# A change to a kernel

A Trainium2 kernel in raw Bass. Each change is traced through the code before it is run; then its result is given, and at the end why.

## The inputs

From the reference program:

~~~python
kernel_name = 'mk_gnn_ffn_d1_gnn_r8_116ae7'
~~~

The reference program's inputs, by name, type and shape:

~~~text
x: float32 [6250, 256]
src: int32 [100000]
dst: int32 [100000]
edge_attr_3: float32 [100000, 3]
L0_gnn_W: float32 [256, 256]
L0_gnn_a_src: float32 [8, 32]
L0_gnn_a_dst: float32 [8, 32]
L0_gnn_edge_W: float32 [256, 3]
L0_gnn_edge_b: float32 [256]
L0_gnn_bias: float32 [256]
L0_ffn_Wr: float32 [256, 8]
L0_ffn_br: float32 [8]
L0_ffn_ln_g: float32 [8, 256]
L0_ffn_ln_b: float32 [8, 256]
L0_ffn_W1: float32 [8, 256, 1024]
L0_ffn_b1: float32 [8, 1024]
L0_ffn_W2: float32 [8, 1024, 256]
L0_ffn_b2: float32 [8, 256]
~~~

## The kernel

This version passes the check below. Parts that the changes do not touch are left out, as marked.

~~~python
from contextlib import ExitStack
import concourse.bass as bass
from concourse import mybir
F32 = mybir.dt.float32
I32 = mybir.dt.int32
ALU = mybir.AluOpType
ACT = mybir.ActivationFunctionType
AX = mybir.AxisListType
ds = bass.ds
P = 128
N, IN, H, D, EF, E = 6250, 256, 8, 32, 3, 100000
X, HID, TOPK = 8, 1024, 2
HD = H * D
KH = IN // P
HW = H * (D + 1)
HS = HD + H
J = -(-N // P)
NP = J * P
GT = 7
GROUPS = J // GT
U = 2
UE = U * P
CS = 8
CT = CS * U
SLOTS = -(-(-(-E // UE) + J - 1) // CS) * CS
PAIRS = SLOTS - J + 1
T = PAIRS * U
NCH = SLOTS // CS
EP = T * P
R = 8
SG = -(-SLOTS // P)
TS = SLOTS * U
HALVES = 2 * NCH
RING, RENC, HJ, OH, OT = 18, 5, 4, 4, 3
# ... lines 35 to 41 stand in the diff
LN_EPS = 1e-5
BIG = 1.5e38
assert GROUPS * GT == J and SLOTS % CS == 0 and RING % 2 == 0
H_AT = 0
W1_AT = 0
W1_WORDS = KH * X * HID
W2_AT = W1_AT + W1_WORDS
W2_WORDS = HID // P * X * IN
ACC_AT = W2_AT + W2_WORDS
ACC_WORDS = J * HS
B1_AT = ACC_AT
B1_WORDS = X * HID
REST_AT = ACC_AT + ACC_WORDS
ARENA = REST_AT + 2720
LOGITS_AT = ARENA - J * X
EX_AT = B1_AT + B1_WORDS
W2_EARLY = 2
XB = 3
XB_AT = W2_AT + W2_EARLY * (HID // P) * IN
class Chip:
    pass
def semaphores(nc, ctx, *names):
    return [ctx.enter_context(nc.semaphore(n)) for n in names]
def merge_stats(nc, dve, st, mv, turn, merged, var_made):
    nc.vector.tensor_tensor(mv[:, 0, :], st[:, :, 1], st[:, :, 4], ALU.add).then_inc(merged, 1)
    nc.vector.tensor_tensor(mv[:, 1, :], st[:, :, 1], st[:, :, 4], ALU.subtract).then_inc(merged, 1)
    nc.vector.tensor_tensor(mv[:, 2, :], st[:, :, 2], st[:, :, 5], ALU.add).then_inc(merged, 1)
    dve.wait_ge(merged, turn * 4 + 2)
    nc.vector.tensor_tensor(mv[:, 1, :], mv[:, 1, :], mv[:, 1, :], ALU.mult).then_inc(merged, 1)
    nc.vector.tensor_scalar(mv[:, 4, :], mv[:, 0, :], 0.5, None, ALU.mult)
    dve.wait_ge(merged, turn * 4 + 4)
    nc.vector.scalar_tensor_tensor(mv[:, 3, :], mv[:, 1, :], IN / 4.0, mv[:, 2, :], ALU.mult, ALU.add).then_inc(var_made, 1)
def prepare(nc, c, d):
    with ExitStack() as ctx:
        (consts_made, zeros_made, w_loaded, small_loaded, hi_loaded, hi_tile_made, hi_row_made, val_in_psum, below_made, counted,
         t_capped, j_made, t_made, t_stored, t_loaded, wa_made, wa_copied, stats, merged, var_made, sd_made, rs_made, xn_made,
         xT_made, xT_copied, h_made, h_copied, rows_stored, zeros_stored, tiles_gathered, rel_made, src_made, turned,
         turned_back, lists_stored, derived, links_made, prev_loaded, ends_same,
         ends_made, rel_stored) = semaphores(
            nc, ctx, "p_consts", "p_zeros", "p_w", "p_small", "p_hi", "p_hitile", "p_hirow", "p_val", "p_below", "p_counted",
# ... lines 82 to 85 left out
        x_loaded = semaphores(nc, ctx, *[f"p_x{i}" for i in range(GROUPS)])
        class Region:
            def __init__(self, start, end):
                self.at, self.end = start, end
            def take(self, n, rows=slice(0, P)):
                self.at += n
                assert self.at <= self.end
                return c.arena[rows, self.at - n:self.at]
        work, lists = Region(H_AT + J * HS, ACC_AT), Region(ACC_AT, REST_AT)
        row = slice(0, 1)
        h_all = c.h_all
        x_all = work.take(J * IN)
        w_nat = work.take(KH * IN).rearrange("p (k i) -> p k i", k=KH)
# ... lines 99 to 102 left out
        slot_id, t_col, t_col_i, j_col, j_col_i = (work.take(SG) for _ in range(5))
# ... lines 104 to 106 left out
        xn = work.take(GT * IN).rearrange("p (k i) -> p k i", k=GT)
        xT = work.take(3 * IN).rearrange("p (b i) -> p b i", b=3)
        hi_row, hi_tile, iota_t, val_row = (work.take(PAIRS, row) for _ in range(4))
        p_int, p_by32, p_by8 = (work.take(1) for _ in range(3))
        p_by32_f, p_by8_f, p_low = (work.take(1) for _ in range(3))
        bo_row, low_row = work.take(2 * 32), work.take(P)
        dst_rows, src_rows, rel, src_f, ea_rows = (lists.take(SG * n).rearrange("p (g e) -> p g e", g=SG) for n in (UE, UE, UE, UE, (EF + 1) * UE))
        link = lists.take(SG * UE)
# ... lines 115 to 119 left out
        ps = c.psum
        XT, HB, VAL, WA = 0, 3, 6, 7
# ... lines 122 to 125 left out
        def _(pool):
            ia = dict(allow_small_or_imprecise_dtypes=True)
            pool.iota(c.iota_row[:, :], [[1, P]], base=0, channel_multiplier=0, **ia).then_inc(consts_made, 1)
            pool.iota(c.iota_p[:, :], [[0, 1]], base=0, channel_multiplier=1, **ia).then_inc(consts_made, 1)
            pool.memset(eps[:, :], LN_EPS).then_inc(consts_made, 1)
            pool.memset(c.ones[:, :], 1.0).then_inc(consts_made, 1)
# ... lines 132 to 137 left out
            for g in range(SG):
                for rows, table in ((dst_rows, dst_pairs), (src_rows, src_pairs), (ea_rows, ea_pairs)):
                    rows = rows[:, g, :] if rows is ea_rows else rows[:, g, :].bitcast(I32)
# ... lines 141 to 143 left out
        def _(sp):
            with nc.allow_non_contiguous_dma(reason="last target of each edge pair"):
                sp.dma_start(hi_row.bitcast(I32), dst_pairs.rearrange("s e -> e s")[UE - 1:UE, :]).then_inc(hi_loaded, 16)
            for i in range(GROUPS):
                sp.dma_start(x_all[:, i * GT * IN:(i + 1) * GT * IN].rearrange("p (k i) -> p k i", k=GT), d.x[i * GT * P:(i + 1) * GT * P, :].rearrange("(k p) i -> p k i", p=P)
                             ).then_inc(x_loaded[i], 16)
# ... lines 150 to 159 left out
            def tables(i):
                sp.wait_ge(h_copied, i * GT + (GT + 2))
                sp.dma_start(d.h_tab[ds(i * (GT * P), GT * P), :].rearrange("(k p) n -> p k n", p=P),
                             h_all[:, ds(i * (GT * HS), GT * HS)].rearrange("p (k n) -> p k n", k=GT)).then_inc(rows_stored, 16)
# ... lines 164 to 187 left out
        def _(act):
            act.sem_inc(h_copied, 2)
# ... lines 190 to 201 left out
            def deviation(i):
                act.wait_ge(var_made, i + 1)
                nc.scalar.activation(sd, mv[:, 3, :], ACT.Sqrt, bias=eps[:, :], scale=1.0 / IN).then_inc(sd_made, 1)
            def take_xT(i, k):
                act.wait_ge(xT_made, i * GT + (k + 1))
                act.wait_ge(h_made, i * GT + (k + 1))
                nc.scalar.copy(xT[:, bank(k), :], ps[:, XT + bank(k), 0:IN]).then_inc(xT_copied, 1)
            def take_h(i, k):
                act.wait_ge(h_made, i * GT + (k + 3))
                nc.scalar.copy(h_all[:, ds((i * GT + k) * HS, HS)], ps[:, HB + bank(k), 0:HS]).then_inc(h_copied, 1)
# ... lines 212 to 225 left out
        def _(pe):
            pe.sem_inc(h_made, 2)
# ... lines 228 to 240 left out
            def turn(i, k):
                pe.wait_ge(xn_made, i * GT + (k + 1))
                pe.wait_ge(xT_copied, i * GT + (k + 1))
                for m in range(KH):
                    last = nc.tensor.transpose(ps[:, XT + bank(k), m * P:(m + 1) * P], xn[:, k, m * P:(m + 1) * P], c.ident[:, :])
                last.then_inc(xT_made, 1)
            def project(i, k):
                pe.wait_ge(xT_copied, i * GT + (k + 3))
# ... lines 249 to 273 left out
        def _(dve):
            dve.sem_inc(xT_copied, 2)
# ... lines 276 to 279 left out
            nc.vector.tensor_scalar(c.ident[:, :], c.iota_row[:, :], c.iota_p[:, :], None, ALU.is_equal).then_inc(c.consts_ready, 1)
            nc.vector.tensor_scalar(c.tri[:, :], c.iota_row[:, :], c.iota_p[:, :], None, ALU.is_gt).then_inc(c.consts_ready, 1)
# ... lines 282 to 286 left out
            nc.vector.tensor_tensor(val_row, hi_tile.bitcast(I32), iota_t, ALU.add).then_inc(hi_row_made, 1)
# ... lines 288 to 292 left out
            nc.vector.scalar_tensor_tensor(p_low, p_by8_f, -float(H), c.iota_p[:, :], ALU.mult, ALU.add).then_inc(derived, 1)
# ... lines 294 to 297 left out
            def statistics(i):
                for k in range(GT):
                    nc.vector.bn_stats(st[:, k, :], x_all[:, ds((i * GT + k) * IN, IN)]).then_inc(stats, 1)
# ... lines 301 to 305 left out
            def normalise(i, k):
                nc.vector.tensor_scalar(xn[:, k, :], x_all[:, ds((i * GT + k) * IN, IN)], mv[:, 4, k:k + 1],
                                        rs[:, k:k + 1], ALU.subtract, ALU.mult).then_inc(xn_made, 1)
            dve.wait_ge(x_loaded[0], 16)
# ... lines 310 to 312 left out
            def next_group(i):
                statistics(i + 1)
                for k in range(GT):
                    dve.wait_ge(xT_made, i * GT + (k + 1))
# ... lines 317 to 319 left out
            dve.wait_ge(x_loaded[1], 16)
            next_group(0)
            dve.wait_ge(val_in_psum, 1)
            for g in range(SG):
# ... lines 324 to 328 left out
                nc.vector.tensor_reduce(t_col[:, g:g + 1], below, AX.X, ALU.add).then_inc(counted, 1)
# ... lines 330 to 335 left out
            nc.vector.tensor_scalar(j_col_i.bitcast(I32), j_col, float(HS), None, ALU.mult).then_inc(t_made, 1)
            nc.vector.tensor_scalar(j_col, j_col, float(P), None, ALU.mult).then_inc(j_made, 1)
            for i in range(2, GROUPS):
                dve.wait_ge(x_loaded[i], 16)
# ... lines 340 to 343 left out
            nc.vector.tensor_tensor(rel, dst_rows.bitcast(I32), j_col.unsqueeze(2).to_broadcast([P, SG, UE]), ALU.subtract).then_inc(rel_made, 1)
# ... lines 345 to 348 left out
            nc.vector.tensor_tensor(links[:, :, 1:P], tiles[:, :, 1:P], tiles[:, :, 0:P - 1], ALU.is_equal).then_inc(links_made, 1)
# ... lines 350 to 361 left out
            nc.vector.tensor_scalar(links[:, :, 1:P], links[:, :, 1:P], -0.5, 2 * BIG, ALU.add, ALU.mult).then_inc(links_made, 1)
            nc.vector.memset(links[:, :, 0:1], -BIG).then_inc(links_made, 1)
            for q in range(1, 4):
                nc.vector.tensor_tensor(ends[:, :, q], rel[:, :, (0, 0, P - 1, P)[q]], rel[:, :, (0, P - 1, P, UE - 1)[q]], ALU.is_equal).then_inc(ends_same, 1)
            dve.wait_ge(prev_loaded, 16)
            nc.vector.tensor_tensor(ends[:, :, 0], prev, rel[:, :, 0], ALU.is_equal).then_inc(ends_same, 1)
            dve.wait_ge(ends_same, 4)
            nc.vector.tensor_scalar(ends, ends, -0.5, 2 * BIG, ALU.add, ALU.mult).then_inc(ends_made, 1)
            dve.wait_ge(turned_back, 4)
def load_words(nc, row, engine):
    _, values = nc.values_load_multi_w_load_instructions(
# ... lines 373 to 375 left out
def edges(nc, c, d):
    with ExitStack() as ctx:
        (hd_done, enc_done, red_done, agg_done, back_done, turned, chained, spread, factored, flipped) = semaphores(
            nc, ctx, "g_hd", "g_enc", "g_red", "g_agg", "g_back", "g_turned", "g_chained", "g_spread", "g_factored", "g_flipped")
        (hj_made, relu_done, square_made, oh_made, red_taken, leaky_made, factor_made, exp_made, ex_made, first_kept) = semaphores(
            nc, ctx, "g_hj", "g_relu", "g_square", "g_oh", "g_redtaken", "g_leaky", "g_factor", "g_exp", "g_ex", "g_first")
        (oht_made, prod_made, msg_made, acc_made, alpha_made, scanned, ends_made, chain_scanned, fall_made,
         joined, shifted, diag_made, scale_made, rescaled, cleared) = semaphores(
            nc, ctx, "g_oht", "g_prod", "g_msg", "g_acc", "g_alpha", "g_scanned", "g_ends", "g_cscanned", "g_fall",
            "g_joined", "g_shifted", "g_diag", "g_scale", "g_rescaled", "g_cleared")
        gathered = semaphores(nc, ctx, *[f"g_gat{k}" for k in range(GATS)])
        rel_loaded = semaphores(nc, ctx, *[f"g_rel{b}" for b in range(OT)])
        ea_loaded = semaphores(nc, ctx, "g_ea0", "g_ea1")
# ... lines 389 to 391 left out
        at, end = H_AT + J * HS, ACC_AT
        def take(n, rows=slice(0, P)):
            nonlocal at
            at += n
            assert at <= end
            return c.arena[rows, at - n:at]
# ... lines 398 to 402 left out
        rows = take(RING * U * HS).rearrange("p (r k n) -> p r k n", r=RING, k=U)
        at, end = REST_AT, ARENA
# ... lines 405 to 409 left out
        scale = take(H)
        first = take(2)
# ... lines 412 to 416 left out
        ps = c.psum
# ... lines 418 to 429 left out
        def _(pool):
# ... lines 431 to 440 left out
        def _(sp):
# ... lines 442 to 481 left out
        def _(act):
# ... lines 483 to 548 left out
        def _(pe):
# ... lines 550 to 602 left out
            def factors(ch):
                pe.wait_ge(diag_made, ch + 1)
                nc.tensor.matmul(ps[:, SM, 0:H], c.ones[0:H, :], diag, start=True, stop=True).then_inc(factored, 1)
# ... lines 606 to 638 left out
        def _(dve):
            def select(half):
                dve.wait_ge(rel_loaded[half % OT], (half // OT + 1) * 16)
                nc.vector.tensor_scalar(oht[:, half % OT, :], oht[:, half % OT, :], c.iota_p[:, :], None, ALU.is_equal).then_inc(oht_made, 1)
            def product(s):
# ... lines 644 to 646 left out
                part = renc[:, g % RENC, x, :]
                nc.vector.scalar_tensor_tensor(part, part, c.a_dst[:, x:x + 1], ps[:, HDT + x, :], ALU.add, ALU.mult).then_inc(prod_made, 1)
            def message(a):
                if a % CS == 0:
                    dve.wait_ge(ex_made, a // CS + 1)
                part = rows[:, a % RING, :, :]
                nc.vector.tensor_tensor(part[:, :, 0:HD].rearrange("p k (h f) -> p k h f", h=H), part[:, :, 0:HD].rearrange("p k (h f) -> p k h f", h=H),
                                        part[:, :, HD:HS].unsqueeze(3).to_broadcast([P, U, H, D]), ALU.mult).then_inc(msg_made, 1)
            def take_sums(a, js):
# ... lines 656 to 661 left out
                nc.vector.tensor_tensor(a_j, a_j, ps[:, sums_bank(a), 0:HS], ALU.add).then_inc(acc_made, 1)
            def logits(ch):
# ... lines 664 to 673 left out
                nc.vector.scalar_tensor_tensor(alpha, alpha, 0.2, alpha, ALU.mult, ALU.max).then_inc(alpha_made, 1)
# ... lines 675 to 680 left out
            def tile_ends(ch):
# ... lines 682 to 684 left out
                nc.vector.tensor_tensor(by_tile.rearrange("p (t q) -> p t q", q=2), c.tile_mask[:, :].unsqueeze(2).to_broadcast([P, CT, 2]),
                                        ends.unsqueeze(1).to_broadcast([P, CT, 2]), ALU.mult).then_inc(ends_made, 1)
# ... lines 687 to 698 left out
            def shift(ch):
                dve.wait_ge(spread, ch + 1)
                nc.vector.tensor_tensor(picks.rearrange("p (q t) -> p q t", q=2), ps[:, SM, 0:2 * CT].rearrange("p (t q) -> p q t", q=2),
                                        c.tile_mask[:, :].unsqueeze(1).to_broadcast([P, 2, CT]), ALU.mult).then_inc(joined, 1)
                dve.wait_ge(joined, 2 * ch + 1)
                nc.vector.tensor_reduce(ends, picks.rearrange("p (q t) -> p q t", q=2), AX.X, ALU.add).then_inc(joined, 1)
# ... lines 705 to 707 left out
            def fall_factors(ch):
                dve.wait_ge(factor_made, ch + 1)
                eye = c.ident[0:H, 0:H]
                nc.vector.scalar_tensor_tensor(diag, eye, fall, eye, ALU.mult, ALU.subtract).then_inc(diag_made, 1)
            def node_scale(ch):
                dve.wait_ge(factored, ch + 1)
                dve.wait_ge(first_kept, ch + 1)
                nc.vector.tensor_scalar(scale, ps[:, SM, 0:H], first[:, ch % 2:ch % 2 + 1], 1.0, ALU.mult, ALU.add).then_inc(scale_made, 1)
            def rescale(ch, j):
# ... lines 717 to 719 left out
                nc.vector.tensor_tensor(a_j, a_j, scale.unsqueeze(2).to_broadcast([P, H, D]), ALU.mult).then_inc(rescaled, 1)
                d_j = acc[:, ds(j + HD, H)]
                nc.vector.tensor_tensor(d_j, d_j, scale, ALU.mult).then_inc(rescaled, 1)
# ... lines 723 to 761 left out
def attend(nc, c, d):
    with ExitStack() as ctx:
        (biased, den_step, x2_made, stats, merged, var_made, sd_made, scale_made, xn_made, xT_made, xT_copied, logits_made, logits_copied) = semaphores(
            nc, ctx, "t_biased", "t_den", "t_x2", "t_stats", "t_merged", "t_var", "t_sd", "t_scale", "t_xn", "t_xT", "t_xTc", "t_lg", "t_lgc")
        x_loaded = c.x_loaded
        x2_stored, xn_stored = semaphores(nc, ctx, *[f"t_x2st{b}" for b in range(XB)]), semaphores(nc, ctx, "t_xnst0", "t_xnst1")
# ... lines 768 to 770 left out
        at, end = XB_AT + XB * GT * IN, ACC_AT
        def take(n):
            nonlocal at
            at += n
            assert at <= end
            return c.arena[:, at - n:at]
# ... lines 777 to 785 left out
        at, end = REST_AT, LOGITS_AT
        att = (take(GW), att1)
        l_scale = take(J)
        ps = c.psum
# ... lines 790 to 795 left out
        def _(sp):
            def load(i):
                sp.dma_start(x2[i % XB], d.x[group(i), :].rearrange("(k p) i -> p k i", p=P)).then_inc(x_loaded[i % XB], 16)
# ... lines 799 to 810 left out
        def _(pool):
            for i in range(GROUPS):
                pool.wait_ge(den_step, 3 * i + 3)
                a_k = att[i % 2].rearrange("p (k i) -> p k i", k=GT)
                nc.gpsimd.tensor_tensor(a_k, a_k, c.gnn_bias[:, :].unsqueeze(1).to_broadcast([P, GT, IN]), ALU.add).then_inc(biased, 1)
        @block.scalar
        def _(act):
            def deviations(i):
                act.wait_ge(var_made, i + 1)
                nc.scalar.activation(sd[:, 0, :], mv[:, 3, :], ACT.Sqrt, bias=c.eps[:, :], scale=1.0 / IN)
                nc.scalar.activation(sd[:, 1, :], mv[:, 3, :], ACT.Sqrt, bias=eps2, scale=(1.0 + LN_EPS) / IN).then_inc(sd_made, 1)
            def normalise(i, k):
                nc.scalar.activation(xn[:, i % 2, k, :], x2[i % XB][:, k, :], ACT.Identity, bias=shift[:, 0, k:k + 1], scale=rs[:, 1, k:k + 1]).then_inc(xn_made, 1)
            def take_xT(n):
                act.wait_ge(xT_made, n + 1)
                if n >= 3:
                    act.wait_ge(logits_made, n - 2)
                nc.scalar.copy(xT[:, bank(n), :], ps[:, bank(n), 0:IN]).then_inc(xT_copied, 1)
# ... lines 829 to 844 left out
        def _(pe):
            def turn(n):
                i, k = divmod(n, GT)
                pe.wait_ge(xn_made, n + 1)
                if n >= 3:
                    pe.wait_ge(xT_copied, n - 2)
                for m in range(KH):
                    last = nc.tensor.transpose(ps[:, bank(n), m * P:(m + 1) * P], xn[:, i % 2, k, m * P:(m + 1) * P], c.ident[:, :])
                last.then_inc(xT_made, 1)
            def project(n):
                pe.wait_ge(xT_copied, n + 1)
# ... lines 856 to 859 left out
            for n in range(J):
                turn(n)
# ... lines 862 to 866 left out
        def _(dve):
            def mean_of_rows(i):
# ... lines 869 to 875 left out
                nc.vector.tensor_tensor(att[i % 2].rearrange("p (k h f) -> p k h f", k=GT, h=H), sums[:, :, 0:HD].rearrange("p k (h f) -> p k h f", h=H),
                                        den.unsqueeze(3).to_broadcast([P, GT, H, D]), ALU.mult).then_inc(den_step, 1)
            def add_rows(i):
                dve.wait_ge(biased, i + 1)
                dve.wait_ge(x_loaded[i % XB], 16 * (i // XB + 1))
                nc.vector.tensor_tensor(x2[i % XB], x2[i % XB], att[i % 2].rearrange("p (k i) -> p k i", k=GT), ALU.add).then_inc(x2_made, 1)
# ... lines 882 to 888 left out
            def scales(i):
# ... lines 890 to 894 left out
                nc.vector.tensor_tensor(shift[:, 0, :], mv[:, 4, :], rs[:, 1, :], ALU.mult).then_inc(scale_made, 1)
                nc.vector.tensor_tensor(l_scale[:, i * GT:(i + 1) * GT], sd[:, 1, :], rs[:, 0, :], ALU.mult).then_inc(scale_made, 1)
                dve.wait_ge(scale_made, 4 * i + 2)
                nc.vector.tensor_scalar(shift[:, 0, :], shift[:, 0, :], -1.0, None, ALU.mult).then_inc(scale_made, 1)
            nc.vector.memset(eps2, LN_EPS * LN_EPS)
            mean_of_rows(0)
            mean_of_rows(1)
            for i in range(GROUPS):
                add_rows(i)
                if i + 2 < GROUPS:
                    mean_of_rows(i + 2)
                scales(i)
            dve.wait_ge(logits_made, J)
            dve.wait_ge(scale_made, 4 * GROUPS)
            jx = lambda ap: ap.rearrange("p (j e) -> p j e", e=X)
            nc.vector.tensor_tensor(jx(logits), jx(ps[:, LG, 0:J * X]), l_scale.unsqueeze(2).to_broadcast([P, J, X]), ALU.mult).then_inc(logits_copied, 1)
            dve.wait_ge(logits_copied, 1)
            nc.vector.tensor_tensor(jx(logits), jx(logits), c.br[:, :].unsqueeze(1).to_broadcast([P, J, X]), ALU.add).then_inc(logits_copied, 1)
# ... lines 913 to 920 stand in the diff
        def take(n):
            nonlocal at
            at += n
            assert at <= LOGITS_AT
            return c.arena[:, at - n:at]
        same, score_, oh1, oh2, rest, total, before, tile_of = (take(C) for _ in range(8))
        top1, pick1, top2, pick2, gap, gate_sum = (take(J) for _ in range(6))
        rev, tiles, upto, offset, count = (take(X) for _ in range(5))
        tile_start = take(J)
        tile_id = take(XS_TILES)
        many = take(XS_TILES * X)
        place = take(TOPK * J)
        jx = lambda ap: ap.rearrange("p (j e) -> p j e", e=X)
        over_x = lambda ap: ap.unsqueeze(2).to_broadcast([P, J, X])
        over_j = lambda ap: ap.unsqueeze(1).to_broadcast([P, J, X])
        gates = take(TOPK * J).rearrange("p (j k) -> p j k", k=TOPK)
# ... lines 937 to 944 stand in the diff
        columns = many[:, 0:LIST_TILES]
        ps = c.psum
        block = ctx.enter_context(nc.Block())
        @block.gpsimd
        def _(pool):
            ia = dict(allow_small_or_imprecise_dtypes=True)
            pool.iota(rev, [[-1, X]], base=X, channel_multiplier=0, **ia).then_inc(iotas, 1)
            pool.iota(tile_start, [[P, J]], base=0, channel_multiplier=0, **ia).then_inc(iotas, 1)
            pool.iota(tile_id, [[1, XS_TILES]], base=0, channel_multiplier=0, **ia).then_inc(iotas, 1)
            pool.wait_ge(step, 33)
            pool.iota(columns, [[1, LIST_TILES]], base=0, channel_multiplier=0, **ia).then_inc(iotas, 1)
        @block.sync
        def _(sp):
            sp.wait_ge(step, 16)
            with nc.allow_non_contiguous_dma(reason="the two gates of a token"):
                sp.dma_start(d.gates[0:TOPK * NP, :].rearrange("(j p k) n -> p j (k n)", p=P, k=TOPK), gates).then_inc(gates_stored, 16)
            for e in range(W2_EARLY, X):
                sp.dma_start(c.w2[:, e],
                             d.W2[e].rearrange("(h p) n -> p h n", p=P)).then_inc(c.w2_loaded, 16)
            sp.dma_start(c.b1_rows, d.b1.rearrange("e (h n) -> (e h) n", n=P)).then_inc(c.b1_loaded, 16)
            sp.wait_ge(gates_stored, 16)
        @block.scalar
# ... lines 967 to 986 stand in the diff
                nc.vector.tensor_reduce(top, jx(values), AX.X, ALU.max).then_inc(step, 1)
                dve.wait_ge(step, n + 1)
                nc.vector.tensor_tensor(jx(same), jx(values), over_x(top), ALU.is_equal).then_inc(step, 1)
                dve.wait_ge(step, n + 2)
                nc.vector.tensor_tensor(jx(score_), jx(same), over_j(rev), ALU.mult).then_inc(step, 1)
                dve.wait_ge(step, n + 3)
                nc.vector.tensor_reduce(pick, jx(score_), AX.X, ALU.max).then_inc(step, 1)
                dve.wait_ge(step, n + 4)
                nc.vector.tensor_tensor(jx(onehot), over_j(rev), over_x(pick), ALU.is_equal).then_inc(step, 1)
                dve.wait_ge(step, n + 5)
            dve.wait_ge(iotas, 3)
            choose(logits, top1, pick1, oh1, 0)
            nc.vector.scalar_tensor_tensor(rest, oh1, -3.0e38, logits, ALU.mult, ALU.add).then_inc(step, 1)
            dve.wait_ge(step, 6)
            choose(rest, top2, pick2, oh2, 6)
            nc.vector.tensor_tensor(gap, top2, top1, ALU.subtract).then_inc(step, 1)
            nc.vector.tensor_tensor(total, oh1, oh2, ALU.add).then_inc(step, 1)
            dve.wait_ge(p_made, 1)
            nc.vector.tensor_scalar(gate_sum, gap, 1.0, None, ALU.add).then_inc(step, 1)
# ... lines 1006 to 1008 left out
            nc.vector.tensor_tensor(gate2, gap, gate1, ALU.mult).then_inc(step, 1)
            dve.wait_ge(ranks, 1)
            for e in range(X):
                nc.vector.tensor_tensor_scan(before[:, e:C:X], c.ones[:, 0:J], ps[:, 1, e:C:X], 0.0, ALU.mult, ALU.add).then_inc(step, 1)
# ... lines 1013 to 1017 left out
            nc.vector.tensor_tensor(m, count.unsqueeze(2).to_broadcast([P, X, J]), tile_start.unsqueeze(1).to_broadcast([P, X, J]),
                                    ALU.is_gt).then_inc(step, 1)
            dve.wait_ge(step, 27)
            nc.vector.tensor_reduce(tiles, m, AX.X, ALU.add).then_inc(step, 1)
            dve.wait_ge(step, 28)
            nc.vector.tensor_tensor_scan(upto, c.ones[:, 0:X], tiles, 0.0, ALU.mult, ALU.add).then_inc(step, 1)
# ... lines 1024 to 1026 left out
            nc.vector.tensor_tensor(u, tile_id.unsqueeze(2).to_broadcast([P, XS_TILES, X]), upto.unsqueeze(1).to_broadcast([P, XS_TILES, X]),
                                    ALU.is_ge).then_inc(step, 1)
            dve.wait_ge(step, 31)
            nc.vector.tensor_scalar(offset, offset, float(P), None, ALU.mult).then_inc(step, 1)
            nc.vector.tensor_reduce(tile_id, u, AX.X, ALU.add).then_inc(step, 1)
            nc.vector.tensor_tensor(before, before, ps[:, 0, 0:C], ALU.add).then_inc(step, 1)
            dve.wait_ge(step, 34)
            nc.vector.tensor_scalar(c.tile_e[:, :], tile_id[0:1, :], float(X - 1), None, ALU.min).then_inc(step, 1)
            nc.vector.tensor_tensor(jx(before), jx(before), over_j(offset), ALU.add).then_inc(step, 1)
            dve.wait_ge(step, 36)
            nc.vector.tensor_tensor(oh1, oh1, before, ALU.mult).then_inc(step, 1)
            nc.vector.tensor_tensor(oh2, oh2, before, ALU.mult).then_inc(step, 1)
            dve.wait_ge(step, 38)
            nc.vector.tensor_reduce(place[:, 0:J], jx(oh1), AX.X, ALU.add).then_inc(step, 1)
            nc.vector.tensor_reduce(place[:, J:2 * J], jx(oh2), AX.X, ALU.add).then_inc(step, 1)
            dve.wait_ge(step, 40)
            nc.vector.tensor_copy(c.place_i[:, :], place).then_inc(list_step, 1)
            nc.vector.tensor_scalar(token_here, tile_start, c.iota_p[:, :], None, ALU.add).then_inc(list_step, 1)
            nc.vector.tensor_scalar(pad, c.iota_p[:, :], float(TOPK), float(TOPK * NP + 1), ALU.mult, ALU.add).then_inc(list_step, 1)
            dve.wait_ge(list_step, 3)
            nc.vector.tensor_scalar(tile_i.bitcast(I32), c.place_i[:, :], 7, None, ALU.logical_shift_right).then_inc(list_step, 1)
            for k in range(TOPK):
                nc.vector.tensor_scalar(value[:, k * J:(k + 1) * J], token_here, float(TOPK), float(k + 1), ALU.mult, ALU.add).then_inc(list_step, 1)
            dve.wait_ge(list_step, 6)
            nc.vector.tensor_copy(tile_no, tile_i.bitcast(I32)).then_inc(list_step, 1)
            dve.wait_ge(list_step, 7)
# ... lines 1053 to 1069 stand in the diff
            dve.wait_ge(list_step, 10)
            nc.vector.tensor_scalar(token.bitcast(I32), code.bitcast(I32), 1, None, ALU.logical_shift_right).then_inc(list_step, 1)
            dve.wait_ge(list_step, 11)
            nc.vector.tensor_copy(c.first_rows, token[:, 0:AHEAD].bitcast(I32)).then_inc(list_step, 1)
            for n, (ap, on) in enumerate(((token, AHEAD), (token, 0), (code, 0))):
                nc.vector.tensor_copy(c.lists[:, :, n], ap[:, on:on + MOE_TILES].bitcast(I32)).then_inc(list_step, 1)
            dve.wait_ge(list_step, 15)
def experts_of(nc, row, engine):
    _, values = nc.values_load_multi_w_load_instructions(
        row, engines=(engine,), min_val=0, max_val=X - 1, skip_runtime_bounds_check_because="route caps the table at X - 1")
# ... lines 1080 to 1087 stand in the diff
        w2 = c.arena[:, W2_AT:W2_AT + W2_WORDS]
        HC = HID // P
        at = ACC_AT
        def take(n, rows=slice(0, P)):
            nonlocal at
            at += n
            assert at <= LOGITS_AT
            return c.arena[rows, at - n:at]
        w_now = take(2 * KH * HID).rearrange("p (b k n) -> p b k n", b=2, k=KH)
        hT = take(2 * HID).rearrange("p (b n) -> p b n", b=2)
        b2 = take(X * IN)
        b1 = take(X * HC)
        b1_now = take(2 * HC).rearrange("p (b h) -> p b h", b=2)
        xt = take(2 * IN).rearrange("p (b i) -> p b i", b=2)
        gate = take(2)
        xT = take(2 * IN).rearrange("p (b i) -> p b i", b=2)
        y = take(2 * IN).rearrange("p (b i) -> p b i", b=2)
        ps = c.psum
        UP, DOWN, XT = 0, 4, 6
        STEPS = MOE_TILES // 2
        lists = c.lists.rearrange("p u n -> p (u n)")
        block = ctx.enter_context(nc.Block())
        @block.sync
        def _(sp):
            sp.dma_start(b2, d.b2.rearrange("e n -> (e n)").partition_broadcast(P)).then_inc(b2_loaded, 16)
        @block.gpsimd
        def _(pool):
            pool.sem_inc(gate_done, 1)
            def rows_of(index, b):
# ... lines 1117 to 1134 stand in the diff
                pool.indirect_dma_start(d.out[:, :], bass.IndirectOffsetOnAxis(ap=c.idx[:, b, 1:2], axis=0), y[:, b, :], None,
                                        compute_op=ALU.add).then_inc(y_stored[b], 16)
            rows_of(c.first_rows[:, 0:1], 0)
            rows_of(c.first_rows[:, 1:2], 1)
            pool.wait_ge(xT_made, 1)
# ... lines 1140 to 1151 stand in the diff
                for m in range(KH):
                    last = nc.tensor.transpose(ps[:, XT + b, m * P:(m + 1) * P], xt[:, b, m * P:(m + 1) * P], c.ident[:, :])
                last.then_inc(xT_made, 1)
            def up(b):
                for h in range(HC):
                    for m in range(KH):
                        last = nc.tensor.matmul(ps[:, UP + 2 * b + h // 4, h % 4 * P:(h % 4 + 1) * P], w_now[:, b, m, h * P:(h + 1) * P],
                                                xT[:, b, m * P:(m + 1) * P], start=(m == 0), stop=(m == KH - 1))
                    if h % 4 == 3:
                        last.then_inc(up_done, 1)
            pe.wait_ge(c.b1_loaded, 16)
            nc.tensor.transpose(ps[:, DOWN, 0:X * HC], c.b1_rows, c.ident[0:X * HC, 0:X * HC]).then_inc(b1_turned, 1)
            pe.wait_ge(x_loaded[0], 16)
            turn_rows(0)
            pe.wait_ge(x_loaded[1], 16)
            turn_rows(1)
            pe.wait_ge(b1_made, 1)
            pe.wait_ge(w_copied, 1)
# ... lines 1170 to 1203 stand in the diff
                                                    bias=b1_now[:, b, h:h + 1])
                    last.then_inc(gelu_done, 1)
            gelu(0, 0)
            gelu(0, 1)
# ... lines 1208 to 1213 stand in the diff
                nc.vector.tensor_copy(b1_now[:, b, :], b1[:, ds(e * HC, HC)])
                for m in range(KH):
                    last = nc.vector.tensor_copy(w_now[:, b, m, :], w1[:, m, ds(e * HID, HID)])
                last.then_inc(w_copied, 1)
            def scale(b, e):
                for m in range(KH):
                    last = nc.vector.tensor_scalar(xT[:, b, m * P:(m + 1) * P], ps[:, XT + b, m * P:(m + 1) * P], c.ln_g[:, m, ds(e, 1)],
                                                   c.ln_b[:, m, ds(e, 1)], ALU.mult, ALU.add)
                last.then_inc(xT_copied, 1)
            dve.wait_ge(b1_turned, 1)
            nc.vector.tensor_copy(b1, ps[:, DOWN, 0:X * HC]).then_inc(b1_made, 1)
            dve.wait_ge(b1_made, 1)
            dve.wait_ge(c.w1_loaded, 16 * X)
            for b in range(2):
                e = dve.value_load(c.tile_e[0:1, b:b + 1], min_val=0, max_val=X - 1)
                weights(b, e)
# ... lines 1230 to 1250 stand in the diff
    with ExitStack() as ctx:
        def sb(name, shape, dt=F32):
            return ctx.enter_context(nc.sbuf_tensor(name, shape, dt))
        c.arena = sb("arena", [P, ARENA])
        c.psum = ctx.enter_context(nc.psum_tensor("psum", [P, 8, 512], F32))
        c.iota_row = sb("iota_row", [P, P])
        c.iota_p = sb("iota_p", [P, 1])
        c.ident = sb("ident", [P, P])
        c.tri = sb("tri", [P, P])
        c.ones = sb("ones", [P, P])
        c.eps = sb("eps", [P, 1])
        c.h_all = c.arena[:, H_AT:H_AT + J * HS]
        c.acc = c.arena[:, ACC_AT:ACC_AT + ACC_WORDS]
        c.ew = sb("ew", [P, P])
        c.w2 = c.arena[:, W2_AT:W2_AT + W2_WORDS].rearrange("p (e h n) -> p e h n", e=X, n=IN)
        c.x2 = [c.arena[:, XB_AT + b * GT * IN:XB_AT + (b + 1) * GT * IN].rearrange("p (k i) -> p k i", k=GT) for b in range(XB)]
        c.x_loaded = semaphores(nc, ctx, *[f"x_loaded{b}" for b in range(XB)])
# ... lines 1268 to 1274 left out
        c.nrel = sb("nrel", [P, SG * UE])
# ... lines 1276 to 1281 left out
        c.idx = sb("idx", [P, 2, 4], I32)
        c.gate = sb("gate", [1, 1])
        c.place_i = sb("place_i", [P, TOPK * J], I32)
        c.lists = c.src[:, 0:3 * MOE_TILES].rearrange("p (u n) -> p u n", n=3)
        c.first_rows = c.src[:, 3 * MOE_TILES:3 * MOE_TILES + AHEAD]
        c.tile_e = sb("tile_e", [1, XS_TILES], I32)
        (c.consts_ready, c.w1_loaded, c.w2_loaded, c.b1_loaded) = semaphores(nc, ctx, "consts_ready", "w1_loaded", "w2_loaded", "b1_loaded")
# ... lines 1289 to 1294 left out
        d.xn = nc.dram_tensor("xn", [NP + P, IN], F32)
# ... lines 1296 to 1298 left out
def kernel(**inputs):
# ... lines 1300 to 1303 left out
    x = np.concatenate([np.asarray(inputs["x"]), np.zeros((NP - N, IN), f)])
# ... lines 1305 to 1336 left out
~~~

## The check

Each version is built for the chip and then run in the instruction-level simulator with its race detector on. The run must end, and the outputs must be finite and agree with the reference within bounds. A version can fail by a data race, a semaphore race, a deadlock, NaN or inf, wrong values, a read of memory that it has not written, or a refusal by the build. The simulator fills memory that was never written with NaN and refuses most reads of bytes that still belong to an earlier tile. The race detector takes semaphore waits and drains, with what follows from them, as order. Queue order serves between TensorE's matmuls and transposes, except in the row-tile case below; on another engine it does not order a compute instruction's write after an earlier compute instruction's read, whatever the distance. It also counts as data races, when nothing orders them, two engines on one PSUM bank and 32-partition quadrant, reads included; two matmuls from different row tiles of one tiling mode into one bank and quadrant; and two Pool instructions in which different Q7 cores both read or both write the same 16 partitions, the cores being counted from each operand's start partition. A wait on an engine's compute instruction covers its earlier compute instructions. Most reads of SBUF or PSUM bytes last written under another tensor's name are refused, padding included.

## Change 1, to the kernel above

~~~diff
--- before.py
+++ after.py
@@ -35,7 +35,7 @@
 LAG = 2 * CS
 GATS = 6
 MOE_TILES = (TOPK * NP + X * (P - 1)) // P
-MOE_TILES += MOE_TILES % 2
+assert MOE_TILES % 2
 XS_TILES = MOE_TILES + 2
 AHEAD = 3
 LIST_TILES = MOE_TILES + AHEAD + 1
@@ -913,8 +913,8 @@
             dve.wait_ge(logits_copied, 2)
 def route(nc, c, d):
     with ExitStack() as ctx:
-        (iotas, step, p_made, ranks, gates_stored, list_step, picked, listed) = semaphores(
-            nc, ctx, "r_iotas", "r_step", "r_p", "r_ranks", "r_gatesst", "r_lstep", "r_picked", "r_listed")
+        (iotas, step, p_made, ranks, gates_stored, list_step, rows_made, tiles_made, picked, listed) = semaphores(
+            nc, ctx, "r_iotas", "r_step", "r_p", "r_ranks", "r_gatesst", "r_lstep", "r_rows", "r_tiles", "r_picked", "r_listed")
         logits = c.arena[:, LOGITS_AT:LOGITS_AT + J * X]
         C = J * X
         at = EX_AT
@@ -937,8 +937,10 @@
         gate1, gate2 = gates[:, :, 0], gates[:, :, 1]
         ROWS = GT
         COLS = TOPK * J
-        in_row = take(ROWS * P).rearrange("p (q n) -> p q n", q=ROWS)
-        in_tile = c.nrel[:, 0:ROWS * LIST_TILES].rearrange("p (q n) -> p q n", q=ROWS)
+        at = ACC_AT
+        in_row = take(2 * ROWS * P).rearrange("p (b q n) -> p b q n", b=2, q=ROWS)
+        in_tile, in_list = (take(2 * ROWS * LIST_TILES).rearrange("p (b q n) -> p b q n", b=2, q=ROWS) for _ in range(2))
+        assert at <= EX_AT
         tile_no, tile_i, row_no, value = (ap[:, 0:COLS] for ap in (same, score_, rest, total))
         unused, code, token = (ap[:, COLS:COLS + LIST_TILES] for ap in (same, score_, rest))
         token_here, pad = tile_of[:, 0:J], tile_of[:, J:J + 1]
@@ -967,20 +969,25 @@
         def _(act):
             act.wait_ge(step, 12)
             nc.scalar.activation(gap, gap, ACT.Exp).then_inc(p_made, 1)
+            for i in range(COLS // ROWS):
+                act.wait_ge(tiles_made, i + 1)
+                if i >= 2:
+                    act.wait_ge(listed, (i - 1) * ROWS)
+                for q in range(ROWS):
+                    n = i * ROWS + q
+                    nc.scalar.activation(in_list[:, i % 2, q, :], in_tile[:, i % 2, q, :], ACT.Identity, scale=value[:, n:n + 1]).then_inc(picked, 1)
         @block.tensor
         def _(pe):
             pe.wait_ge(step, 13)
             nc.tensor.matmul(ps[:, 0, 0:C], c.tri[:, :], total, start=True, stop=True)
             nc.tensor.matmul(ps[:, 1, 0:C], c.ones[:, :], total, start=True, stop=True).then_inc(ranks, 1)
-            def collect(i, first, last):
+            for i in range(COLS // ROWS):
+                pe.wait_ge(rows_made, i + 1)
                 for q in range(ROWS):
-                    pe.wait_ge(picked, i * ROWS + (q + 1))
-                    nc.tensor.matmul(ps[:, 2, 0:LIST_TILES], in_row[:, q, :], in_tile[:, q, :], start=first and q == 0,
-                                     stop=last and q == ROWS - 1).then_inc(listed, 1)
-            collect(0, True, False)
-            with pe.Fori(1, COLS // ROWS - 1) as i:
-                collect(i, False, False)
-            collect(COLS // ROWS - 1, False, True)
+                    n = i * ROWS + q
+                    pe.wait_ge(picked, n + 1)
+                    nc.tensor.matmul(ps[:, 2, 0:LIST_TILES], in_row[:, i % 2, q, :], in_list[:, i % 2, q, :], start=n == 0,
+                                     stop=n == COLS - 1).then_inc(listed, 1)
         @block.vector
         def _(dve):
             def choose(values, top, pick, onehot, n):
@@ -1053,17 +1060,17 @@
             nc.vector.scalar_tensor_tensor(row_no, tile_no, -float(P), place, ALU.mult, ALU.add).then_inc(list_step, 1)
             dve.wait_ge(list_step, 8)
             dve.wait_ge(iotas, 4)
-            dve.sem_inc(listed, ROWS)
-            with dve.Fori(0, COLS // ROWS) as i:
-                for part in (range(ROWS // 2 + 1), range(ROWS // 2 + 1, ROWS)):
-                    q0, n = part[0], len(part)
-                    dve.wait_ge(listed, i * ROWS + (q0 + n))
-                    nc.vector.tensor_tensor(in_row[:, q0:q0 + n, :], c.iota_row[:, :].unsqueeze(1).to_broadcast([P, n, P]),
-                                            row_no[:, ds(i * ROWS + q0, n)].unsqueeze(2).to_broadcast([P, n, P]), ALU.is_equal)
-                    for q in part:
-                        nc.vector.tensor_scalar(in_tile[:, q, :], columns, tile_no[:, ds(i * ROWS + q, 1)], value[:, ds(i * ROWS + q, 1)],
-                                                ALU.is_equal, ALU.mult).then_inc(picked, 1)
-            dve.wait_ge(listed, ROWS + COLS)
+            for i in range(COLS // ROWS):
+                cols = slice(i * ROWS, (i + 1) * ROWS)
+                if i >= 2:
+                    dve.wait_ge(picked, (i - 1) * ROWS)
+                nc.vector.tensor_tensor(in_tile[:, i % 2], columns.unsqueeze(1).to_broadcast([P, ROWS, LIST_TILES]),
+                                        tile_no[:, cols].unsqueeze(2).to_broadcast([P, ROWS, LIST_TILES]), ALU.is_equal).then_inc(tiles_made, 1)
+                if i >= 2:
+                    dve.wait_ge(listed, (i - 1) * ROWS)
+                nc.vector.tensor_tensor(in_row[:, i % 2], c.iota_row[:, :].unsqueeze(1).to_broadcast([P, ROWS, P]),
+                                        row_no[:, cols].unsqueeze(2).to_broadcast([P, ROWS, P]), ALU.is_equal).then_inc(rows_made, 1)
+            dve.wait_ge(listed, COLS)
             nc.vector.tensor_scalar(unused, ps[:, 2, 0:LIST_TILES], 0.0, pad, ALU.is_equal, ALU.mult).then_inc(list_step, 1)
             dve.wait_ge(list_step, 9)
             nc.vector.scalar_tensor_tensor(code.bitcast(I32), unused, -1.0, ps[:, 2, 0:LIST_TILES], ALU.add, ALU.add).then_inc(list_step, 1)
@@ -1080,8 +1087,8 @@
     return values
 def experts(nc, c, d):
     with ExitStack() as ctx:
-        (x_loaded0, x_loaded1, b2_loaded, xT_made, xT_copied, w_copied, b1_turned, b1_made, up_done, gelu_done, down_done, sum_made, y_made, gate_done, idx_copied) = semaphores(
-            nc, ctx, "e_x0", "e_x1", "e_b2", "e_xT", "e_xTc", "e_w", "e_b1t", "e_b1", "e_up", "e_gelu", "e_down", "e_sum", "e_y", "e_gate", "e_idx")
+        (x_loaded0, x_loaded1, b2_loaded, xT_made, xT_copied, w_copied, b1_turned, b1_made, up_done, gelu_done, down_done, sum_made, y_made, gate_done, idx_copied, table_loaded) = semaphores(
+            nc, ctx, "e_x0", "e_x1", "e_b2", "e_xT", "e_xTc", "e_w", "e_b1t", "e_b1", "e_up", "e_gelu", "e_down", "e_sum", "e_y", "e_gate", "e_idx", "e_table")
         gate_loaded, y_stored = semaphores(nc, ctx, "e_gat0", "e_gat1"), semaphores(nc, ctx, "e_yst0", "e_yst1")
         x_loaded = (x_loaded0, x_loaded1)
         w1 = c.arena[:, W1_AT:W1_AT + W1_WORDS].rearrange("p (k n) -> p k n", k=KH)
@@ -1117,18 +1124,20 @@
                 pool.indirect_dma_start(xt[:, b, :], None, d.xn[:, :], bass.IndirectOffsetOnAxis(ap=index, axis=0)).then_inc(x_loaded[b], 16)
             def pass_gate():
                 nc.gpsimd.tensor_tensor(c.gate[:, :], c.ones[0:1, 0:1], c.ones[0:1, 0:1], ALU.add).then_inc(gate_done, 1)
-            def turn(i, b):
+            def turn(i, b, rows=True):
                 pool.wait_ge(idx_copied, i * 2 + (b + 1))
-                pool.wait_ge(xT_made, i * 2 + (b + 2))
+                if rows:
+                    pool.wait_ge(xT_made, i * 2 + (b + 2))
                 pool.wait_ge(gate_done, i * 4 + (2 * b + 1))
                 pass_gate()
-                rows_of(c.idx[:, b, 0:1], 1 - b)
+                if rows:
+                    rows_of(c.idx[:, b, 0:1], 1 - b)
                 pool.indirect_dma_start(gate[:, b:b + 1], None, d.gates[:, :], bass.IndirectOffsetOnAxis(ap=c.idx[:, b, 2:3], axis=0)
                                         ).then_inc(gate_loaded[b], 16)
                 pool.wait_ge(y_made, i * 2 + (b + 1))
                 if b:
                     pool.wait_ge(y_stored[0], i * 16 + 16)
-                elif not isinstance(i, int):
+                elif not isinstance(i, int) or i:
                     pool.wait_ge(y_stored[1], i * 16)
                 pool.wait_ge(gate_done, i * 4 + (2 * b + 2))
                 pass_gate()
@@ -1140,12 +1149,15 @@
             rows_of(c.first_rows[:, 2:3], 0)
             turn(0, 0)
             turn(0, 1)
-            with pool.Fori(1, STEPS) as i:
+            with pool.Fori(1, STEPS - 1) as i:
                 for b in range(2):
                     turn(i, b)
+            turn(STEPS - 1, 0, rows=False)
+            turn(STEPS - 1, 1, rows=False)
+            turn(STEPS, 0, rows=False)
             for b in range(2):
-                pool.wait_ge(y_stored[b], 16 * STEPS)
-                pool.wait_ge(x_loaded[b], 16 * ((MOE_TILES + AHEAD + 1 - b) // 2))
+                pool.wait_ge(y_stored[b], 16 * (STEPS + 1 - b))
+                pool.wait_ge(x_loaded[b], 16 * (STEPS + 1 - b))
         @block.tensor
         def _(pe):
             def turn_rows(b):
@@ -1170,34 +1182,44 @@
             pe.wait_ge(xT_copied, 1)
             up(0)
             pe.wait_ge(c.w2_loaded, 16 * X)
-            with pe.Fori(0, STEPS) as i:
-                for b in range(2):
-                    e_now = experts_of(nc, c.tile_e[0:1, ds(i * 2 + b, 1)], mybir.EngineType.PE)[0]
+            def tile(i, b, up_next=True, turn_next=True):
+                e_now = experts_of(nc, c.tile_e[0:1, ds(i * 2 + b, 1)], mybir.EngineType.PE)[0]
+                if up_next:
                     pe.wait_ge(xT_copied, i * 2 + (b + 2))
                     pe.wait_ge(w_copied, i * 2 + (b + 2))
                     if b:
                         pe.wait_ge(gelu_done, i * 4 + 2)
-                    elif not isinstance(i, int):
+                    elif not isinstance(i, int) or i:
                         pe.wait_ge(gelu_done, i * 4)
                     up(1 - b)
+                if turn_next:
                     pe.wait_ge(x_loaded[b], i * 16 + 32)
                     pe.wait_ge(xT_copied, i * 2 + (b + 1))
                     turn_rows(b)
-                    pe.wait_ge(gelu_done, i * 4 + (2 * b + 2))
-                    pe.wait_ge(y_made, i * 2 + (b + 1) - 1) if b else None
-                    for h in range(HC):
-                        last = nc.tensor.matmul(ps[:, DOWN + b, 0:IN], hT[:, b, h * P:(h + 1) * P], w2[:, ds(e_now * (HC * IN) + h * IN, IN)],
-                                                start=(h == 0), stop=(h == HC - 1))
-                    last.then_inc(down_done, 1)
+                pe.wait_ge(gelu_done, i * 4 + (2 * b + 2))
+                if b:
+                    pe.wait_ge(y_made, i * 2 + (b + 1) - 1)
+                for h in range(HC):
+                    last = nc.tensor.matmul(ps[:, DOWN + b, 0:IN], hT[:, b, h * P:(h + 1) * P], w2[:, ds(e_now * (HC * IN) + h * IN, IN)],
+                                            start=(h == 0), stop=(h == HC - 1))
+                last.then_inc(down_done, 1)
+            with pe.Fori(0, STEPS - 1) as i:
+                for b in range(2):
+                    tile(i, b)
+            tile(STEPS - 1, 0)
+            tile(STEPS - 1, 1, turn_next=False)
+            tile(STEPS, 0, up_next=False, turn_next=False)
         @block.scalar
         def _(act):
+            nc.scalar.activation(hT[:, 0, 0:1], c.ones[:, 0:1], ACT.Gelu).then_inc(table_loaded, 1)
+            act.wait_ge(table_loaded, 1)
             act.wait_ge(b1_made, 1)
             def gelu(i, b):
                 for n in range(2):
                     act.wait_ge(up_done, i * 4 + (2 * b + n + 1))
                     if n == 0 and b:
                         act.wait_ge(down_done, i * 2)
-                    elif n == 0 and not isinstance(i, int):
+                    elif n == 0 and (not isinstance(i, int) or i):
                         act.wait_ge(down_done, i * 2 - 1)
                     for h in range(4 * n, 4 * n + 4):
                         last = nc.scalar.activation(hT[:, b, h * P:(h + 1) * P], ps[:, UP + 2 * b + n, h % 4 * P:(h % 4 + 1) * P], ACT.Gelu,
@@ -1208,6 +1230,7 @@
             with act.Fori(1, STEPS) as i:
                 for b in range(2):
                     gelu(i, b)
+            gelu(STEPS, 0)
         @block.vector
         def _(dve):
             def weights(b, e):
@@ -1230,21 +1253,30 @@
                 dve.wait_ge(xT_made, b + 1)
                 scale(b, e)
             dve.wait_ge(b2_loaded, 16)
-            with dve.Fori(0, STEPS) as i:
-                for b in range(2):
-                    dve.wait_ge(gate_done, i * 4 + (2 * b + 1))
+            def tile(i, b, prepare_next=True):
+                dve.wait_ge(gate_done, i * 4 + (2 * b + 1))
+                if prepare_next:
                     dve.wait_ge(xT_made, i * 2 + (b + 2))
-                    nc.vector.tensor_copy(c.idx[:, b, 0:3], lists[:, ds((i * 2 + b) * 3, 3)]).then_inc(idx_copied, 1)
+                nc.vector.tensor_copy(c.idx[:, b, 0:3], lists[:, ds((i * 2 + b) * 3, 3)]).then_inc(idx_copied, 1)
+                if prepare_next:
                     e_now, e_after = experts_of(nc, c.tile_e[0:1, ds(i * 2 + b, 3)], mybir.EngineType.DVE)[0::2]
                     dve.wait_ge(gelu_done, i * 4 + (2 * b + 2))
                     weights(b, e_after)
                     dve.wait_ge(xT_made, i * 2 + (b + 3))
                     scale(b, e_after)
-                    dve.wait_ge(down_done, i * 2 + (b + 1))
-                    dve.wait_ge(gate_loaded[b], i * 16 + 16)
-                    nc.vector.tensor_tensor(y[:, b, :], ps[:, DOWN + b, 0:IN], b2[:, ds(e_now * IN, IN)], ALU.add).then_inc(sum_made, 1)
-                    dve.wait_ge(sum_made, i * 2 + (b + 1))
-                    nc.vector.tensor_scalar(y[:, b, :], y[:, b, :], gate[:, b:b + 1], None, ALU.mult).then_inc(y_made, 1)
+                else:
+                    e_now = experts_of(nc, c.tile_e[0:1, ds(i * 2 + b, 1)], mybir.EngineType.DVE)[0]
+                dve.wait_ge(down_done, i * 2 + (b + 1))
+                dve.wait_ge(gate_loaded[b], i * 16 + 16)
+                nc.vector.tensor_tensor(y[:, b, :], ps[:, DOWN + b, 0:IN], b2[:, ds(e_now * IN, IN)], ALU.add).then_inc(sum_made, 1)
+                dve.wait_ge(sum_made, i * 2 + (b + 1))
+                nc.vector.tensor_scalar(y[:, b, :], y[:, b, :], gate[:, b:b + 1], None, ALU.mult).then_inc(y_made, 1)
+            with dve.Fori(0, STEPS - 1) as i:
+                for b in range(2):
+                    tile(i, b)
+            tile(STEPS - 1, 0)
+            tile(STEPS - 1, 1, prepare_next=False)
+            tile(STEPS, 0, prepare_next=False)
 STAGES = [prepare, edges, attend, route, experts]
 def program(nc, d):
     c = Chip()
~~~

### Trace

1. The hunks, in order.
 - Constants: `MOE_TILES` is no longer rounded up. `XS_TILES`, `LIST_TILES` and `STEPS` follow it.
 - `route` semaphores: `rows_made` and `tiles_made` are added.
 - `route` buffers: `in_row` becomes double and moves to `ACC_AT`. `in_tile` leaves `c.nrel`, and `in_list` is new.
 - `route` ScalarE and TensorE: ScalarE now does the scaling and increments `picked`. The 98 matmuls into bank 2 are unrolled.
 - `route` VectorE: comparisons only, two buffers, and the artificial increment of `listed` is gone.
 - `experts` semaphores: `table_loaded`.
 - `experts` Pool: `turn` takes `rows`, with three peeled turns and new final waits.
 - `experts` TensorE: `tile` with `up_next` and `turn_next`, last three peeled.
 - `experts` ScalarE: an early Gelu into `hT`, plus `gelu(STEPS, 0)`.
 - `experts` VectorE: `tile` with `prepare_next`, last three peeled.

2. Constants. J = 49 and NP = 6272. (12544 + 1016)//128 = 13560//128 = 105, which is odd, so the assertion holds. Eight rounded-up groups totalling 12544 need at most 105 tiles, so no tile is dropped. XS_TILES = 107, LIST_TILES = 109, STEPS = 52. Tiles 0 to 101 run in the loop form, then (51,0) = 102, (51,1) = 103 and (52,0) = 104: 105 in all. `token[:, 3:108]` fits in 109 columns, and 98 + 109 = 207 fits in C = 392. `many` has 856 words against 109. The furthest expert triple, at tile 102, reads entries 102 to 104 of 107.

3. Buffers. ACC_AT = 32768 and EX_AT = 40960. `in_row` takes 2·7·128 = 1792 words; `in_tile` and `in_list` take 1526 each. The end is 37612, below EX_AT. The weights being loaded for `c.w2` end at ACC_AT, so they do not touch it. Attention's reads of `acc` belong to the previous block. All three views keep the arena's name and each is fully written before it is read. Does the DMA into `c.b1_rows` land here? Its definition is in omitted lines. The name `B1_AT` alone does not show that it does, so this stays open.

4. `route`, first trips. At i = 0 VectorE writes `in_tile[:, 0]` (`tiles_made` 1) and `in_row[:, 0]` (`rows_made` 1). ScalarE passes `act.wait_ge(tiles_made, i + 1)` and writes seven `in_list` rows, raising `picked` to 7. TensorE waits for `rows_made` 1 and `picked` n + 1. i = 1 uses the other halves.
 Can i = 2 overwrite a half still in use? VectorE waits `picked` >= 7 before `in_tile[:, 0]`, which covers ScalarE's reads of trip 0. It waits `listed` >= 7 before `in_row[:, 0]`. ScalarE waits `listed` >= 7 before `in_list[:, 0]`. At i = 13 all three thresholds are 84 = 12·7, which is exactly the end of trip 11. No half is reused early.

5. `value` is read by ScalarE. VectorE wrote it before `dve.wait_ge(list_step, 6)`, and `tiles_made` comes later from the same engine, so the read is ordered. `columns` is covered by `iotas` 4. A per-partition scale is an operand that ScalarE supports, and every operand is in SBUF. The values are integers below 2^24 times 0 or 1, and the Trainium skill's 1-ULP generation budget for identity (ScalarE: Activation LUTs) is tight. The old product on VectorE gave the same numbers.

6. Bank 2: `start=n == 0` occurs once, the other 97 matmuls accumulate, and VectorE reads it after `listed` 98. `listed` now has only TensorE increments, and the removed `sem_inc` and the `ROWS` offset went together. ScalarE waits only on trips two behind, so no cycle forms.

7. `experts` Pool. Turn t gathers rows for tile t + 3. The last such turn is t = 101, which fetches tile 104 into buffer 0. Buffer 0 thus receives tiles 0, 2, ..., 104 = 53 loads and buffer 1 receives 52. The final wait `16 * (STEPS + 1 - b)` gives 848 and 832, which match both `x_loaded` and `y_stored`. At (52,0) the wait on `y_stored[1]` is 832, reached by tiles 1 to 103. `gate_done` needs 2t + 1 = 209 there: 1 + 2·104 = 209.

8. TensorE. `turn_rows` runs twice up front and for t = 0 to 102, so `xT_made` ends at 105. The wait `x_loaded[0]` at t = 102 is 51·16 + 32 = 848, as supplied. `up` runs once up front and for t = 0 to 103: 105 runs, `up_done` 210. Tile 103 waits `xT_copied` and `w_copied` 105. VectorE supplies 2 + 103 = 105.

9. Bank reuse at tile 104. Even tiles have no `y_made` wait; in the loop, the `xT_copied` wait of `up_next` covers VectorE's earlier read of `DOWN + 0`. Tile 104 has `up_next=False`, so is the bank still being read for tile 102? Tile 103, earlier on TensorE, did `pe.wait_ge(y_made, i * 2 + (b + 1) - 1)` = 103, which covers tiles 0 to 102. VectorE's read is finished, so there is neither an overwrite nor a bank collision.

10. ScalarE. `gelu` runs for tiles 0 and 1, for i = 1 to 51, then (52,0): 105 tiles and `gelu_done` 210. Tile 104 on TensorE waits 208 + 2 = 210. `gelu(52, 0)` waits `down_done` 103, the end of tile 102's reads of `hT[0]`, and `up_done` 209 and 210. The early Gelu writes one column of `hT[0]` from the long-made `c.ones`. `table_loaded` orders the later overwrite.

11. VectorE's index buffer. The dropped `xT_made` wait protected `c.idx[:, b, 0]` while a row gather read it. Tile 103 overwrites slot 1, whose tile 101 gather fetched tile 104. Is that gather finished? Tile 102 still prepares and waits `xT_made` 102 + 3 = 105, so the rows had arrived and been transposed. Tile 104 overwrites slot 0, whose tile 102 turn had `rows=False`. Its gate gather was awaited by VectorE, and its output DMA was awaited by Pool (`y_stored[0]` 832) before `gate_done` reached 209. Both copies are ordered.

12. Progress at the end. VectorE at tile 102 needs TensorE's transpose of tile 104, which needs Pool's turn 101, which needs `idx_copied` 102, made by VectorE's tile 101. Tile 103 then needs only `gate_done` 207 = 1 + 2·103, its down product and its gate. Tile 104 is alike, with `gate_loaded[0]` 848 from 53 gathers. There is no cycle. The shortened expert load uses element 0, the same form as TensorE's. Register use of the peeled copies cannot be counted from the printed lines.

13. Weighing. No printed line shows a fault. The riskiest new access is tile 104's write into `DOWN + 0` without its own wait, closed by tile 103's `y_made` 103. Next is the index overwrite, closed by `xT_made` 105. The place of `c.b1_rows` remains the main doubt. The forecast is a pass.

Verdict before the run: it passes the check (chance of passing: 83 in 100).

### Result

The version passed the check. It also gave the right result on a Trainium2 chip.

## Why change 1 passed

A near version failed with a data race:

~~~text
RaceCondition: Single-core race (core 0)
WRITE(gate) without proper synchronization with prior op WRITE(gate) which is Activation instruction #2665, but this WRITE is only synchronized with Activation instructions through #2664.
Prior Instruction I-30096 : ACT Activation out=[dt.float32@gate_set:[[1, 1], [1, 1]]] in=[dt.float32@ones_set:[[128, 1], [1, 1]], 0, 1, 0] func=ActivationFunctionType.Gelu  update:S[e_table]++1
Current Instruction I-29495 :  PL TensorTensor wait:S[e_gate]>=1 out=[dt.float32@gate_set:[[1, 1], [1, 1]]] in=[dt.float32@ones_set:[[128, 1], [1, 1]], dt.float32@ones_set:[[128, 1], [1, 1]]] op=AluOpType.add  update:S[e_gate]++1
~~~

From that version to this one:

~~~diff
--- before.py
+++ after.py
@@ -1212,5 +1212,5 @@
         @block.scalar
         def _(act):
-            nc.scalar.activation(c.gate[:, :], c.ones[0:1, 0:1], ACT.Gelu).then_inc(table_loaded, 1)
+            nc.scalar.activation(hT[:, 0, 0:1], c.ones[:, 0:1], ACT.Gelu).then_inc(table_loaded, 1)
             act.wait_ge(table_loaded, 1)
             act.wait_ge(b1_made, 1)
~~~

The place that could most easily break is the added warm-up Gelu, whose output needs a destination that no other engine touches meanwhile. In this version it writes `hT[:, 0, 0:1]`. The next printed writer is ScalarE's own `gelu(0, 0)`, and `act.wait_ge(table_loaded, 1)` orders that overwrite. TensorE reads `hT[0]` for tile 0 only after `gelu_done` reaches 2. The column is word 36864 of the arena, inside route's `in_list` (36086 to 37612), but route's TensorE reads ended before `dve.wait_ge(listed, COLS)`, in the earlier block.

The near version wrote `c.gate` instead. Pool's `pass_gate` writes that same word. Its first call waits for `gate_done` 1, which `pool.sem_inc(gate_done, 1)` supplies without ScalarE. The message names exactly this pair: ACT Gelu into `gate_set`, then PL TensorTensor into `gate_set` with `S[e_gate]>=1`, synchronized with ScalarE only through #2664. `table_loaded` is waited on by ScalarE alone, so it could not order Pool.

The deciding rule, that two engines' writes to the same bytes need a semaphore between them, comes from the message and agrees with the Trainium skill (Trainium Architecture — The Big Picture), which calls unsynced access a real hazard. The near version on a chip: not run.

The trace in hindsight. The forecast was right. Step 10 decides it: the early Gelu's `hT` column and `table_loaded`. It does not say that the column overlaps `in_list`; the block boundary covers that. Step 6 is false in "ScalarE waits only on trips two behind": `act.wait_ge(tiles_made, i + 1)` waits on the current trip, and just the `listed` wait lies two behind. No cycle follows, because VectorE makes `tiles_made` before that trip's `listed` is needed. Step 12 is false in "Tile 103 then needs only": VectorE also waits for its own `sum_made` 104. The other counts (105 tiles, 37612, 848, 832, 209, 210) recount correctly. Step 3 on `c.b1_rows` and step 12 on registers rested on left-out or uncountable parts; the pass settles both for this build.

To carry over. When a dummy instruction is added to warm an engine's table, check every writer and reader of its destination: a semaphore that only the same engine waits on does not by itself protect the destination from another engine.
